# A change to a kernel

A Trainium2 kernel in Tile for eight cores. Each change is traced through the code before it is run; then its result is given, and at the end why.

## The inputs

From the reference program:

~~~python
kernel_name = 'mk_seq_postln_d1_jaxref_r4_cd425a'
~~~

The reference program's inputs, by name, type and shape, before any split over the cores:

~~~text
L0_attn_x: bfloat16 [8, 512, 256]
L0_attn_ln_w: bfloat16 [2, 256]
L0_attn_ln_b: bfloat16 [2, 256]
L0_attn_in_proj_w: bfloat16 [2, 1160, 256]
L0_attn_conv_w: bfloat16 [2, 640, 4]
L0_attn_conv_b: bfloat16 [2, 640]
L0_attn_dt_bias: bfloat16 [2, 8]
L0_attn_A_log: bfloat16 [2, 8]
L0_attn_D: bfloat16 [2, 8]
L0_attn_rms_w: bfloat16 [2, 512]
L0_attn_out_proj_w: bfloat16 [2, 256, 512]
L0_ffn_gate_w: bfloat16 [256, 8]
L0_ffn_gate_b: bfloat16 [8]
L0_ffn_w1: bfloat16 [8, 256, 2048]
L0_ffn_b1: bfloat16 [8, 2048]
L0_ffn_w2: bfloat16 [8, 1024, 256]
L0_ffn_b2: bfloat16 [8, 256]
~~~

## The kernel

This version passes the check below. Parts that the changes do not touch are left out, as marked.

~~~python
import concourse.bass as bass
from concourse import mybir
from concourse import replica_groups as rg
F32 = mybir.dt.float32
F16 = mybir.dt.float16
BF16 = mybir.dt.bfloat16
ALU = mybir.AluOpType
ACT = mybir.ActivationFunctionType
EPS = 1e-5
CAP = 192
PRIO = 400
def input_shard_spec():
    return {"L0_attn_x": (("core_a", "core_b", "hbm"), None, None)}
def kernel(tc, ins, outs):
    nc = tc.nc
    V, S, G, T = nc.vector, nc.scalar, nc.gpsimd, nc.tensor
    out = outs[0]
    P = 128
    x_d = ins["L0_attn_x"]
    from contextlib import ExitStack
    with ExitStack() as es:
        cst = es.enter_context(tc.sbuf_pool(name="cst", bufs=1))
# ... lines 23 to 26 left out
        wk2 = aes.enter_context(tc.sbuf_pool(name="wk2", bufs=2))
        wk4 = aes.enter_context(tc.sbuf_pool(name="wk4", bufs=4))
        wk3 = aes.enter_context(tc.sbuf_pool(name="wk3", bufs=3))
        psM = aes.enter_context(tc.psum_pool(name="psM", bufs=2))
        psE = aes.enter_context(tc.psum_pool(name="psE", bufs=2))
        psS = aes.enter_context(tc.psum_pool(name="psS", bufs=1))
        xb = cst.tile([P, 4, 256], BF16, name="xb")
        nc.sync.dma_start(xb[:], x_d[0].rearrange("(c p) d -> p c d", p=P))
        wn, wdt, won = [], [], []
        rows = aw.tile([26, P], BF16, name="rows")
        cwr = aw.tile([10, 512], BF16, name="cwr")
        dtbr = aw.tile([1, 16], BF16, name="dtbr")
        AD = aw.tile([P, 2, 16], BF16, name="AD")
        def load_w(l):
            w_d = ins["L0_attn_in_proj_w"]
            wn.append(wp.tile([P, 9, 256], BF16, name=f"wn{l}"))
            wdt.append(wp.tile([8, 256], BF16, name=f"wdt{l}"))
            won.append(wp.tile([P, 2, 512], BF16, name=f"won{l}"))
            nc.sync.dma_start(wn[l][:, 4:9, :], w_d[l, 512:1152, :].rearrange("(j p) d -> p j d", p=P))
            nc.sync.dma_start(wdt[l][:], w_d[l, 1152:1160, :])
            nc.sync.dma_start(wn[l][:, 0:4, :], w_d[l, 0:512, :].rearrange("(j p) d -> p j d", p=P))
            nc.sync.dma_start(won[l][:], ins["L0_attn_out_proj_w"][l].rearrange("(j p) d -> p j d", p=P))
# ... lines 49 to 58 left out
        gwb = cst.tile([P, 2, 8], BF16, name="gwb")
        nc.sync.dma_start(gwb[:], ins["L0_ffn_gate_w"][:, :].rearrange("(k p) e -> p k e", p=P))
        gbb = cst.tile([1, 8], BF16, name="gbb")
        nc.sync.dma_start(gbb[:], ins["L0_ffn_gate_b"][:].rearrange("(o e) -> o e", o=1))
        b1b = cst.tile([P, P], BF16, name="b1b")
        nc.sync.dma_start(b1b[:], ins["L0_ffn_b1"][:, :].rearrange("e (j p) -> (e j) p", p=P))
        b2b = cst.tile([8, 256], BF16, name="b2b")
        nc.sync.dma_start(b2b[:], ins["L0_ffn_b2"][:, :])
        w1s, w2s = [], []
        def load_expert(e, pool):
            w = pool.tile([P, 2, 2048], BF16, name=f"w1_{e}")
            nc.sync.dma_start(w[:], ins["L0_ffn_w1"][e].rearrange("(k p) f -> p k f", p=P))
            w1s.append(w)
            w = pool.tile([P, 8, 256], BF16, name=f"w2_{e}")
            nc.sync.dma_start(w[:], ins["L0_ffn_w2"][e].rearrange("(k p) f -> p k f", p=P))
            w2s.append(w)
# ... lines 75 to 77 left out
        wz = cst.tile([P, 256], F16, name="wz")
        V.memset(wz[:], 1.0)
        ones = cst.tile([P, P], F16, name="ones")
        V.memset(ones[:], 1.0)
        nhalf = cst.tile([P, 4], F32, name="nhalf")
        V.memset(nhalf[:], -0.5)
        epsT = cst.tile([P, 1], F32, name="epsT")
        V.memset(epsT[:], EPS)
        def sel(nm, op, pat, base, cm, dt=F16):
            t = cst.tile([P, P], dt, name=nm)
            G.affine_select(out=t[:], in_=ones[:], pattern=pat, compare_op=op, fill=0.0, base=base, channel_multiplier=cm)
            return t
# ... lines 90 to 94 left out
        iotai = cst.tile([P, CAP], mybir.dt.int32, name="iotai")
        G.iota(iotai[:], pattern=[[1, CAP]], base=1, channel_multiplier=0)
        iota = cst.tile([P, CAP], F16, name="iota")
        G.tensor_copy(iota[:], iotai[:])
        gw = cst.tile([P, 2, 8], F16, name="gw")
        G.tensor_copy(gw[:], gwb[:])
        b1 = cst.tile([P, 8, 16], F32, name="b1")
        b2 = cst.tile([8, 256], F16, name="b2")
        G.tensor_copy(b2[:], b2b[:])
        vec = aw.tile([P, 26], F32, name="vec")
        cwf = aw.tile([P, 4, 10], F32, name="cwf")
        Aneg = aw.tile([P, 16], F32, name="Aneg")
        Dp = aw.tile([P, 2, 4], F32, name="Dp")
        BTs = []
        for i in range(2):
            t = aw.tile([P, 256], F16, name=f"BT{i}")
# ... lines 111 to 113 left out
        for l in range(2):
            t = aw.tile([P, 5, 516], F16, name=f"pre{l}")
            V.memset(t[:, :, 0:4], 0.0)
            pres.append(t)
        WT = [aw.tile([P, 2, 1160], F16, name=f"WT{l}") for l in range(2)]
        WoT = [aw.tile([P, 4, 256], F16, name=f"WoT{l}") for l in range(2)]
        dconv = [aw.tile([P, 5, 4, P], F16, name=f"dconv{l}") for l in range(2)]
        dD = [aw.tile([P, 4, P], F16, name=f"dD{l}") for l in range(2)]
        def warm(ps, n, rhs=None):
            for _ in range(n):
                T.matmul(ps[:, 256:512], wz[:, 0:128], wz[:] if rhs is None else rhs, start=False, stop=True, skip_group_check=True)
        def prep_vec():
            ps = psM.tile([P, 26], BF16, name="mm", tag="mm")
            T.transpose(ps[:], rows[:], identb[0:26, 0:26])
            V.tensor_copy(vec[:], ps[:])
        def prep_cw():
            ps = psM.tile([P, 4, 10], BF16, name="mm", tag="mm")
            for k in range(4):
                T.transpose(ps[:, k, :], cwr[:].rearrange("r (p k) -> r k p", k=4)[:, k, :], identb[0:10, 0:10])
            V.tensor_copy(cwf[:], ps[:])
        def prep_b1():
            ps = psM.tile([P, P], BF16, name="mm", tag="mm")
            T.transpose(ps[:], b1b[:], identb[:])
            V.tensor_copy(b1[:].rearrange("p e j -> p (e j)"), ps[:])
        def prep_AD():
            S.activation(Aneg[:], AD[:, 0, :], ACT.Exp)
            G.tensor_scalar(Aneg[:], Aneg[:], -1.0, None, ALU.mult)
            for l in range(2):
                for hh in range(2):
                    G.tensor_copy(Dp[64 * hh:64 * hh + 64, l, :], AD[64 * hh:64 * hh + 64, 1, :].rearrange("p (l q two) -> p l q two", l=2, two=2)[:, l, :, hh])
        def prep_xbc(l):
            for k in range(2):
                ps = psM.tile([P, 5, P], BF16, name="mm", tag="mm")
                for j in range(5):
                    T.transpose(ps[:, j, :], wn[l][:, 4 + j, k * P:(k + 1) * P], identb[:])
                S.copy(WT[l][:, k, 512:1152], ps[:].rearrange("p a b -> p (a b)"))
            ps = psM.tile([P, 2, 8], BF16, name="mm", tag="mm")
            for k in range(2):
                T.transpose(ps[:, k, :], wdt[l][:, k * P:(k + 1) * P], identb[0:8, 0:8])
            S.copy(WT[l][:, :, 1152:1160], ps[:])
        def prep_z(l):
            for k in range(2):
                ps = psM.tile([P, 4, P], BF16, name="mm", tag="mm")
                for j in range(4):
                    T.transpose(ps[:, j, :], wn[l][:, j, k * P:(k + 1) * P], identb[:])
                S.copy(WT[l][:, k, 0:512], ps[:].rearrange("p a b -> p (a b)"))
        def prep_o(l):
            ps = psM.tile([P, 4, 256], BF16, name="mm", tag="mm")
            for j in range(4):
                for m in range(2):
                    T.transpose(ps[:, j, m * P:(m + 1) * P], won[l][:, m, j * P:(j + 1) * P], identb[:])
            for j in range(4):
                V.tensor_scalar(WoT[l][:, j, :], ps[:, j, :], vec[:, 18 + 4 * l + j:19 + 4 * l + j], None, ALU.mult)
        def prep_dconv(l, eng):
            for j in (4, 0, 1, 2, 3):
                for k in range(4):
                    eng.tensor_scalar(dconv[l][:, j, k, :], ident[:], cwf[:, k, 5 * l + j:5 * l + j + 1], None, ALU.mult)
        def prep_dD(l, eng):
            for j in range(4):
                eng.tensor_scalar(dD[l][:, j, :], ident[:], Dp[:, l, j:j + 1], None, ALU.mult)
        x1T = cst.tile([P, 2, 512], F16, name="x1T")
        hn = [cst.tile([P, 4, 256], F32, name=f"hn{l}") for l in range(2)]
        hx = cst.tile([P, 4, 256], F32, name="hx")
        hs = [xb, hn[0]]
        res = [xb, hx]
        x1h = cst.tile([P, 4, 256], F16, name="x1h")
        Ps0 = cst.tile([P, 4, 2 * CAP], F16, name="Ps0")
        xg0 = cst.tile([P, 2, 2 * CAP], F16, name="xg0")
        gmv = cst.tile([P, 4, 2], F32, name="gmv")
        grs = cst.tile([P, 4], F32, name="grs")
        lg = cst.tile([P, 4, 8], F32, name="lg")
        m8 = cst.tile([P, 4, 8], F32, name="m8")
        mk = cst.tile([P, 4, 8], F16, name="mk")
        posm = cst.tile([P, 4, 8], F32, name="posm")
        posB = cst.tile([P, 4, 8], F32, name="posB")
        st = {}
        def ln2(src, c0, dst, tag, pool):
            bs = sm.tile([P, 2, 6], F32, name="bs" + tag)
            mv = sm.tile([P, 2, 2], F32, name="mv" + tag)
            rs = sm.tile([P, 2], F32, name="rs" + tag)
            def stat(c):
                def f():
                    V.bn_stats(bs[:, c, :], src[:, c0 + c, :])
                    V.bn_aggr(mv[:, c, :], bs[:, c, :])
                return f
            def norm():
                if pool:
                    V.tensor_scalar(rs[:], mv[:, :, 1], EPS, None, ALU.add)
                    G.tensor_tensor(rs[:], rs[:], nhalf[:, 0:2], ALU.pow)
                else:
                    S.activation(rs[:], mv[:, :, 1], ACT.Ln, bias=epsT[:])
                    S.activation(rs[:], rs[:], ACT.Exp, scale=-0.5)
                for c in range(2):
                    V.tensor_scalar(dst(c), src[:, c0 + c, :], mv[:, c, 0:1], rs[:, c:c + 1], ALU.subtract, ALU.mult)
            return stat(0), stat(1), norm
        def A_steps(l, g):
            D = st[(l, g)] = {}
# ... lines 211 to 213 left out
            def l0():
                u = D["u"] = wk2.tile([P, 2, 256], F16, name="u")
                lns.extend(ln2(hs[l], c0, lambda c: u[:, c, :], "a", (l, g) == (1, 1)))
                lns[0]()
            def l1():
                lns[1]()
            def l2():
                lns[2]()
            def a0():
                l0()
                l1()
                l2()
            def a1():
                uT = D["uT"] = wk2.tile([P, 2, 256], F16, name="uT")
                pst = hps.tile([P, 4, 2, P], F16, name=hpt, tag=hpt)
# ... lines 229 to 241 left out
            def a2():
                pst = psS.tile([P, 512], F32, name="sm", tag="sm")
                ps = pst[:, 0:16].rearrange("p (c h) -> p c h", c=2)
                if (l, g) == (1, 0):
                    warm(pst, 4)
                for c in range(2):
                    T.matmul(ps[:, c, :], ones[0:1, :], dtbr[:, 8 * l:8 * l + 8], start=(c == 0), stop=False, skip_group_check=True)
                    for k in range(2):
                        T.matmul(ps[:, c, :], D["uT"][:, k, c * P:(c + 1) * P], WT[l][:, k, 1152:1160], start=False, stop=(k == 1), skip_group_check=True)
                D["pdt"] = ps
            def a2s():
                ps = D["pdt"]
                ab = sm.tile([P, 2, 8], F32, name="ab")
# ... lines 255 to 257 left out
                dt = D["dt"] = wk2.tile([P, 2, 8], F32, name="dt")
                V.scalar_tensor_tensor(dt[:], ps, 0.0, ab[:], ALU.max, ALU.add)
                dA = sm.tile([P, 2, 8], F32, name="dA")
                V.tensor_tensor(dA[:], dt[:], Aneg[:, 8 * l:8 * l + 8].unsqueeze(1).broadcast_to([P, 2, 8]), ALU.mult)
                dAh = D["dAh"] = wk2.tile([P, 2, 8], F16, name="dAh")
                V.tensor_scalar(dAh[:], dA[:], -30000.0, None, ALU.max)
                Wt = D["Wt"] = [wk3.tile([P, 8, P], F16, name="Wt") for _ in range(2)]
                for c in range(2):
                    for eng, o in ((V, slice(0, 4)), (V if (l, g, c) == (1, 1, 0) else G, slice(4, 8))):
                        eng.tensor_tensor(Wt[c][:, o], tri_inc[:].unsqueeze(1).broadcast_to([P, 4, P]),
                                          dAh[:, c, o].unsqueeze(2).broadcast_to([P, 4, P]), ALU.mult)
            def a3(js):
                def f():
                    ps = hps.tile([P, 2, 256], F32, name=hpt, tag=hpt)
                    n = len(js)
                    for i, j in enumerate(js):
                        for k in range(2):
                            T.matmul(ps[:, i, :], WT[l][:, k, 512 + j * P:512 + (j + 1) * P], D["uT"][:, k, :], start=(i == 0 and k == 0), stop=(k == 1), skip_group_check=True)
                    (S.copy if js[0] == 0 or l == 1 else V.tensor_copy)(pres[l][:, js[0]:js[0] + n, 4 + 256 * g:260 + 256 * g], ps[:, 0:n, :])
                return f
            def a4():
                ps = psS.tile([P, 2, 8], F32, name="sm", tag="sm")
                T.matmul(ps[:].rearrange("p c h -> p (c h)"), tri_gt[:], D["dAh"][:].rearrange("p c h -> p (c h)"), start=True, stop=True)
                de = D["de"] = wk2.tile([P, 2, 8], F16, name="de")
                S.activation(de[:], ps[:], ACT.Exp)
                D["L"] = [wk4.tile([P, 8, P], F16, name="L") for _ in range(2)]
                D["E"] = wk2.tile([P, 2, 4, P], F16, name="E")
                D["El"] = wk2.tile([P, 2, 4, 1], F32, name="El")
            def a5(c, q):
                def f():
                    ps = psE.tile([P, 4, P], F32, name="pe", tag="pe")
                    T.matmul(ps[:], tri_gt[:], D["Wt"][c][:, 4 * q:4 * q + 4, :], start=True, stop=True)
                    S.activation(D["L"][c][:, 4 * q:4 * q + 4, :], ps[:], ACT.Exp)
                return f
            def a5e(c):
                def f():
                    ps = psE.tile([P, 4, P], F32, name="pe", tag="pe")
                    for hh in range(2):
                        T.matmul(ps[64 * hh:64 * hh + 64], ones[:, 0:64], D["Wt"][c][:].rearrange("p (q two) t -> p q two t", two=2)[:, :, hh, :], start=True, stop=True, skip_group_check=True)
                    S.activation(D["E"][:, c], ps[:], ACT.Exp)
                    S.activation(D["El"][:, c], ps[:, :, P - 1:P], ACT.Exp)
                return f
            def a6(js):
                def f():
                    if js[0] == 4:
                        D["xT"] = wk2.tile([P, 4, 256], F16, name="xT")
                        D["CC"] = wk2.tile([P, 256], F16, name="CC")
                        D["BT"] = BTs[g]
                    ps = psE.tile([P, 2, 256], F32, name="pe", tag="pe") if js[0] == 2 and (l == 0 or g == 1) else psM.tile([P, 2, 256], F32, name="mm", tag="mm")
                    for i, j in enumerate(js):
                        for k in range(4):
                            T.matmul(ps[:, i, :], dconv[l][:, j, k, :], pres[l][:, j, 256 * g + 1 + k:256 * g + 257 + k], start=(i == 0 and k == 0), stop=(k == 3), skip_group_check=True)
                    for i, j in enumerate(js):
                        cb = vec[:, 5 * l + j:5 * l + j + 1]
                        if j < 4:
                            S.activation(D["xT"][:, j, :], ps[:, i, :], ACT.Silu, bias=cb)
                        else:
                            S.activation(D["BT"][0:64, :], ps[0:64, i, :], ACT.Silu, bias=cb[0:64])
                            S.activation(D["CC"][64:128, :], ps[64:128, i, :], ACT.Silu, bias=cb[64:128])
                            (G if (l, g) == (1, 0) else V).tensor_copy(D["CC"][0:64, :], D["CC"][64:128, :])
                return f
            def a7(jp):
                def f():
                    if jp == 0:
                        D["zs"] = wk2.tile([P, 4, 256], F16, name="zs")
                    ps = psM.tile([P, 2, 256], F32, name="mm", tag="mm")
                    for i in range(2):
                        j = 2 * jp + i
                        for k in range(2):
                            T.matmul(ps[:, i, :], WT[l][:, k, j * P:(j + 1) * P], D["uT"][:, k, :], start=(i == 0 and k == 0), stop=(k == 1), skip_group_check=True)
                    S.activation(D["zs"][:, 2 * jp:2 * jp + 2, :], ps[:], ACT.Silu)
                return f
            def hp(f):
                def g():
                    with tc.high_priority(offset=PRIO):
                        f()
                return g
            H = dict(ln=hp(a0), ln0=hp(l0), ln1=hp(l1), ln2=hp(l2), uT=hp(a1), dt=hp(a2), sp=hp(a2s), p4=a3((4,)), p01=a3((0, 1)), p23=a3((2, 3)), de=a4)
            C = dict(L=[a5(0, 0), a5(0, 1), a5(1, 0), a5(1, 1)], E=[a5e(0), a5e(1)], bc=a6((4,)), x=[a6((0, 1)), a6((2, 3))], z=[a7(0), a7(1)])
            return H, C
        def B_pre(l, g):
            D = st[(l, g)]
            def p0():
                px = psS.tile([P, 2, 4, P], F16, name="px", tag="px")
                for cc in range(2):
                    for j in range(4):
                        T.transpose(px[:, cc, j, :], D["xT"][:, j, cc * P:cc * P + P], ident[:])
                pb = psM.tile([P, 2, P], F16, name="mm", tag="mm") if (l, g) == (0, 1) else psS.tile([P, 2, P], F16, name="pbt", tag="py" if (l, g) == (1, 0) else "sm")
                for cc in range(2):
                    T.transpose(pb[:, cc, :], D["BT"][:, cc * P:cc * P + P], ident[:])
                xdt = D["xdt"] = wk2.tile([P, 2, 8, 64], F16, name="xdt")
                Bt = D["Bt"] = wk2.tile([P, 2, 64], F16, name="Bt")
                (V.tensor_copy if (l, g) == (1, 0) else S.copy)(Bt[:], pb[:, :, 0:64])
                D["xdd"] = []
                for cc in range(2):
                    V.tensor_tensor(xdt[:, cc], px[:, cc].rearrange("p a (b q) -> p (a b) q", q=64),
                                    D["dt"][:, cc, :].unsqueeze(2).broadcast_to([P, 8, 64]), ALU.mult)
                    if 2 * g + cc < 3:
                        xdd = wk2.tile([P, 8, 64], F16, name="xdd")
                        G.tensor_tensor(xdd[:], xdt[:, cc], D["de"][:, cc, :].unsqueeze(2).broadcast_to([P, 8, 64]), ALU.mult)
                        D["xdd"].append(xdd)
            def p1a():
                for cc in range(2):
                    if 2 * g + cc > 0:
                        (V if g == 1 else G).tensor_tensor(D["E"][:, cc], D["E"][:, cc], D["CC"][:, cc * P:cc * P + P].unsqueeze(1).broadcast_to([P, 4, P]), ALU.mult)
            def p1b():
                pg = psE.tile([P, 2, P], F32, name="pe", tag="pe") if g == 1 else psS.tile([P, 2, P], F32, name="pg", tag="pb")
                for cc in range(2):
                    T.matmul(pg[:, cc, :], D["BT"][:, cc * P:cc * P + P], D["CC"][:, cc * P:cc * P + P], start=(cc == 0), stop=True, skip_group_check=True)
                Gm = wk2.tile([P, 2, P], F16, name="Gm")
                V.tensor_tensor(Gm[:], pg[:], tri_inc[:].unsqueeze(1).broadcast_to([P, 2, P]), ALU.mult)
                D["Gm"], D["M"] = Gm, []
            def pm(cc):
                def f():
                    M = wk2.tile([P, 8, P], F16, name="M")
                    V.tensor_tensor(M[:], D["L"][cc][:], D["Gm"][:, cc, :].unsqueeze(1).broadcast_to([P, 8, P]), ALU.mult)
                    D["M"].append(M)
                    if (l, g, cc) == (0, 1, 0):
                        fil = psE.tile([P, 512], F32, name="pe", tag="pe")
                        for _ in range(6):
                            T.matmul(fil[:, 0:256], wz[:, 0:P], M[:, 0:2, :], start=True, stop=True, skip_group_check=True)
                return f
            def p1():
                p1a()
                p1b()
                pm(0)()
                pm(1)()
            return [p0, p1, p1a, p1b, pm(0), pm(1)]
        def B_steps(l, g, cc):
            D = st[(l, g)]
            c = 2 * g + cc
            cs = slice(cc * P, cc * P + P)
            R = {}
            def b2():
                py = R["py"] = (psE.tile([P, 4, P], F32, name="pe", tag="pe") if (g, cc) == (1, 1) else psS.tile([P, 4, P], F32, name="py", tag="py"))
                for q in range(4):
                    T.matmul(py[:, q, :], dD[l][:, q, :], D["xT"][:, q, cs], start=(q == 0), stop=False, skip_group_check=True)
                if c > 0:
                    S0 = st[(l, "S")]
                    for h in range(8):
                        o = slice((h % 2) * 64, (h % 2) * 64 + 64)
                        T.matmul(py[o, h // 2, :], S0[o, h // 2, :], D["E"][o, cc, h // 2, :], start=False, stop=False, skip_group_check=True)
            def b3():
                py = R["py"]
                for h in range(8):
                    o = (h % 2) * 64
                    T.matmul(py[o:o + 64, h // 2, :], D["xdt"][:, cc, h, :], D["M"][cc][:, h, :], start=False, stop=True, skip_group_check=True)
                if cc == 0:
                    D["yz"] = wk2.tile([P, 4, 256], F16, name="yz")
                def state():
                    if c < 3:
                        pS = psS.tile([P, 4, 64], F32, name="pb", tag="pb")
                        for hh in range(2):
                            T.matmul(pS[64 * hh:64 * hh + 64], D["Bt"][:, cc, :], D["xdd"][cc][:].rearrange("p (q two) x -> p q two x", two=2)[:, :, hh, :], start=True, stop=True, skip_group_check=True)
                        Sn = wk2.tile([P, 4, 64], F16, name="Sn")
                        if c == 0:
                            V.tensor_copy(Sn[:], pS[:])
                        else:
                            tmp = wk2.tile([P, 4, 64], F32, name="tmp")
                            (G if (l, g) == (1, 1) else V).tensor_tensor(tmp[:], st[(l, "S")][:], D["El"][:, cc].broadcast_to([P, 4, 64]), ALU.mult)
                            V.tensor_tensor(Sn[:], pS[:], tmp[:], ALU.add)
                        st[(l, "S")] = Sn
                def prod():
                    V.tensor_tensor(D["yz"][:, :, cs], py[:], D["zs"][:, :, cs], ALU.mult)
                    sq = R["sq"] = wk2.tile([P, 4, P], BF16, name="sq")
                    if (l, g) == (1, 1):
                        S.activation(sq[:], D["yz"][:, :, cs], ACT.Square)
                    else:
                        V.tensor_tensor(sq[:], D["yz"][:, :, cs], D["yz"][:, :, cs], ALU.mult)
                for f in ((prod, state) if (l, g) == (1, 1) else (state, prod)):
                    f()
            def b4():
                pqt = psS.tile([P, 512], F32, name="sm", tag="sm")
                pq = pqt[:, 0:1]
                if (l, g) == (1, 1):
                    warm(pqt, 2)
                for j in range(4):
                    T.matmul(pq, R["sq"][:, j, :], ones[:, 0:1], start=(j == 0), stop=(j == 3), skip_group_check=True)
                rr = sm.tile([P, 1], F32, name="rr")
                if c > 1 or (l, c) == (0, 1):
                    S.activation(rr[:], pq, ACT.Ln, scale=1.0 / 512.0, bias=epsT[:])
                    S.activation(rr[:], rr[:], ACT.Exp, scale=-0.5)
                else:
                    V.tensor_scalar(rr[:], pq, 1.0 / 512.0, EPS, ALU.mult, ALU.add)
                    G.tensor_tensor(rr[:], rr[:], nhalf[:, 0:1], ALU.pow)
                R["rr"] = rr
            def b5():
                rr = R["rr"]
                po = psS.tile([P, 256], F32, name="pb", tag="pb")
                for j in range(4):
                    T.matmul(po[:], D["yz"][:, j, cs], WoT[l][:, j, :], start=(j == 0), stop=(j == 3))
                V.scalar_tensor_tensor(hn[l][:, c, :], po[:], rr[:], res[l][:, c, :], ALU.mult, ALU.add)
                if l == 0 and c < 3:
                    G.tensor_tensor(hx[:, c, :], hn[0][:, c, :], xb[:, c, :], ALU.add)
            def b45():
                b4()
                b5()
            return [b2, b3, b45, b4, b5]
        def G_steps(c):
            ya = hn[1][:, c, :]
            def ga():
                bs = sm.tile([P, 6], F32, name="gbs")
                V.bn_stats(bs[:], ya)
                V.bn_aggr(gmv[:, c, :], bs[:])
                S.activation(grs[:, c:c + 1], gmv[:, c, 1:2], ACT.Ln, bias=epsT[:])
                S.activation(grs[:, c:c + 1], grs[:, c:c + 1], ACT.Exp, scale=-0.5)
            def gb():
                V.tensor_scalar(x1h[:, c, :], ya, gmv[:, c, 0:1], grs[:, c:c + 1], ALU.subtract, ALU.mult)
            def g1():
                ps = psE.tile([P, 8, P], F16, name="pe", tag="pe")
                for k in range(5 if c < 2 else 8):
                    T.transpose(ps[:, 7, :], ident[:], ident[:])
                for k in range(2):
                    T.transpose(ps[:, k, :], x1h[:, c, k * P:(k + 1) * P], ident[:])
                S.copy(x1T[:, :, c * P:(c + 1) * P], ps[:, 0:2, :])
                pgt = psM.tile([P, 512], F32, name="mm", tag="mm")
                pg = pgt[:, 0:8]
                T.matmul(pg, ones[0:1, :], gbb[:], start=True, stop=False, skip_group_check=True)
                warm(pgt, 3)
                if c == 3:
                    warm(pgt, 3, mk[:, 1, :].unsqueeze(1).broadcast_to([P, 32, 8]))
                    warm(pgt, 2, x1h[:, 2, :])
                for k in range(2):
                    T.matmul(pg, x1T[:, k, c * P:(c + 1) * P], gw[:, k, :], start=False, stop=(k == 1), skip_group_check=True)
                st[("pg", c)] = pg
            def g2():
                pg = st[("pg", c)]
                V.max(m8[:, c, :], pg)
                V.tensor_scalar(mk[:, c, :], pg, m8[:, c, 1:2], None, ALU.is_ge)
                if c < 2:
                    V.tensor_copy(lg[:, c, :], pg)
            def g3():
                ppt = psS.tile([P, 512], F32, name="px", tag="px")
                pp = ppt[:, 0:8]
                if c < 2:
                    warm(ppt, 2)
                for i in range(c):
                    T.matmul(pp, ones[:], mk[:, i, :], start=(i == 0), stop=False, skip_group_check=True)
                T.matmul(pp, tri_lt[:], mk[:, c, :], start=(c == 0), stop=True, skip_group_check=True)
                V.scalar_tensor_tensor(posm[:, c, :], pp, 1.0, mk[:, c, :], ALU.add, ALU.mult)
            def g4():
                if c < 2:
                    g3()
                for i in range(2):
                    V.tensor_scalar(Ps0[:, c, i * CAP:(i + 1) * CAP], iota[:], posm[:, c, i:i + 1], None, ALU.is_equal)
                if c == 0:
                    st["gat"] = [psS.tile([P, 512], F32, name="py", tag="py"), psS.tile([P, 512], F32, name="pb", tag="pb")]
                for k in range(2):
                    T.matmul(st["gat"][k][:, 0:2 * CAP], x1h[:, c, k * P:(k + 1) * P], Ps0[:, c, :], start=(c == 0), stop=(c == 3), skip_group_check=True)
                if c == 3:
                    fin = psE.tile([P, 512], F32, name="pe", tag="pe")
                    for n, rhs in ((8, mk[:, 3, :].unsqueeze(1).broadcast_to([P, 16, 8])), (5, Ps0[:, 3, 0:P])):
                        for _ in range(n):
                            T.matmul(fin[:, 0:P], wz[:, 0:P], rhs, start=True, stop=True, skip_group_check=True)
                if c == 3:
                    silu_set()
                    V.tensor_copy(xg0[:, 0, :], st["gat"][0][:, 0:2 * CAP])
                    S.copy(xg0[:, 1, :], st["gat"][1][:, 0:2 * CAP])
                if c > 1:
                    V.tensor_copy(lg[:, c, :], st[("pg", c)])
                if c == 3:
                    V.tensor_copy(posB[:], posm[:])
            return dict(a=ga, b=gb, t=g1, m=g2, s=g3, p=g4)
        def merge(a, b):
            i = 0
            for n, f in enumerate(a):
                f()
                while i < len(b) and (i + 1) * len(a) <= (n + 1) * len(b):
                    b[i]()
                    i += 1
            for f in b[i:]:
                f()
        def exp_set():
            nc.scalar.preload_act_table_set("natural_log_exp_and_others")
        def silu_set():
            nc.scalar.preload_act_table_set("silu_and_others")
        def run(*fs):
            for f in fs:
                f()
        order = tc.manual_schedule(engines={mybir.EngineType.Activation})
        with order:
            (H0, C0), (H1, C1) = A_steps(0, 0), A_steps(0, 1)
            wps = psS.tile([P, 512], F32, name="py", tag="py")
            T.matmul(wps[:], ones[:], wz[:, 0:1].broadcast_to([P, 512]), start=True, stop=True, skip_group_check=True)
            warm(wps, 18)
            H0["ln"]()
            warm(wps, 6, st[(0, 0)]["u"][:, 0, :])
            prep_vec()
            prep_cw()
            H1["ln"]()
            H0["uT"]()
            warm(wps, 6, st[(0, 0)]["uT"][:, 0, :])
            prep_AD()
            prep_xbc(0)
            run(H0["dt"], H0["sp"], H0["p4"], H0["p01"], H0["p23"], H0["de"])
            prep_dconv(0, V)
            prep_dD(0, V)
            run(H1["uT"], *C0["L"][:2], H1["dt"], H1["sp"], *C0["L"][2:], *C0["E"], H1["p4"], H1["p01"], H1["p23"], H1["de"])
            prep_z(0)
            prep_o(0)
            run(*C1["L"], *C1["E"], silu_set, C0["bc"], *C0["x"], *C0["z"])
            Bp, B0, B1 = B_pre(0, 0), B_steps(0, 0, 0), B_steps(0, 0, 1)
            run(Bp[1], Bp[0], C1["bc"], B0[0], C1["x"][0], B0[1], C1["x"][1], B0[2], *C1["z"], exp_set)
            (H2, C2), (H3, C3) = A_steps(1, 0), A_steps(1, 1)
            Bp, B2, B3 = B_pre(0, 1), B_steps(0, 1, 0), B_steps(0, 1, 1)
            with tc.manual_schedule(engines={mybir.EngineType.DVE}):
                run(B1[0], Bp[2], B1[1], H2["ln0"], Bp[3], B1[2], H2["ln1"], Bp[4], H2["ln2"], Bp[5], Bp[0])
            prep_xbc(1)
            prep_dconv(1, V)
            prep_dD(1, V)
            run(H2["uT"], B2[0], H2["dt"], H2["sp"], B2[1], H2["p4"], H2["p01"], H2["p23"], H2["de"], B2[2], *B3[:2])
            B1 = B3
            prep_z(1)
            prep_o(1)
            run(*C2["L"][:3], B1[2], C2["L"][3], *C2["E"], silu_set)
            Bp, B0, B1 = B_pre(1, 0), B_steps(1, 0, 0), B_steps(1, 0, 1)
            def fill():
                fil = psS.tile([P, 512], F32, name="px", tag="px")
                for _ in range(4):
                    T.matmul(fil[:, 0:256], wz[:, 0:P], wz[:], start=True, stop=True, skip_group_check=True)
            with tc.manual_schedule(engines={mybir.EngineType.PE, mybir.EngineType.DVE}):
                run(H3["ln"], C2["bc"], C2["x"][0], fill, H3["uT"], fill, C2["x"][1], C2["z"][0], H3["dt"], Bp[1], C2["z"][1])
                run(Bp[0], exp_set, H3["sp"], B0[0], H3["p4"], H3["p01"], H3["p23"], H3["de"], B0[1])
            G.tensor_tensor(hx[:, 3, :], hn[0][:, 3, :], xb[:, 3, :], ALU.add)
            run(*C3["L"], *C3["E"], silu_set, C3["bc"], B0[2], *B1[:2], *C3["x"])
            prep_b1()
            Bp3, B2, B3 = B_pre(1, 1), B_steps(1, 1, 0), B_steps(1, 1, 1)
            Gs = [G_steps(c) for c in range(4)]
            run(B1[2], Bp3[0], *C3["z"], exp_set)
            run(Bp3[1], Gs[0]["a"])
            G0, G1, G2, G3 = Gs
            with tc.manual_schedule(engines={mybir.EngineType.DVE}):
                run(B2[0], B2[1], G1["a"], G0["b"], B3[0], G1["b"], G0["t"], B3[1], G0["m"], B2[3], G1["t"], B2[4], B3[3], G2["a"], G1["m"], B3[4],
                    G3["a"], G2["b"], G0["p"], G3["b"], G2["t"], G3["t"], G1["p"], G2["m"], G3["m"], G2["s"], G2["p"], G3["s"], G3["p"])
        aes.close()
        wk = es.enter_context(tc.sbuf_pool(name="moe", bufs=1))
        wk2 = es.enter_context(tc.sbuf_pool(name="moe2", bufs=2))
        wk3 = es.enter_context(tc.sbuf_pool(name="moe3", bufs=4))
        psH = es.enter_context(tc.psum_pool(name="psH", bufs=4))
# ... lines 597 to 600 left out
        Ps = [Ps0] + [wk.tile([P, 4, 2 * CAP], F16, name=f"Ps{p}") for p in range(1, 4)]
        Pw = [wk.tile([P, 4, 2 * CAP], F16, name=f"Pw{p}") for p in range(4)]
        def slots(p):
            for c in range(4):
                for i in range(2):
                    e = 2 * p + i
                    V.tensor_scalar(Ps[p][:, c, i * CAP:(i + 1) * CAP], iota[:], posB[:, c, e:e + 1], None, ALU.is_equal)
        def wslots(p):
            for c in range(4):
                for i in range(2):
                    e = 2 * p + i
                    G.tensor_scalar(Pw[p][:, c, i * CAP:(i + 1) * CAP], iota[:], posB[:, c, e:e + 1], Wg[:, c, e:e + 1], ALU.is_equal, ALU.mult)
        acct = [psO.tile([P, 2, 256], F32, name=f"acc{g}") for g in range(2)]
        acc = [acct[c // 2][:, c % 2, :] for c in range(4)]
        xgs, pts, ats, yws = {}, {}, {}, {}
        def gather(p):
            xg = wk2.tile([P, 2, 2 * CAP], F16, name="xg")
            for k in range(2):
                ps = psG.tile([P, 2 * CAP], F32, name="gt", tag="gt")
                for c in range(4):
                    T.matmul(ps[:], x1h[:, c, k * P:(k + 1) * P], Ps[p][:, c, :], start=(c == 0), stop=(c == 3))
                (V.tensor_copy if k == 0 else S.copy)(xg[:, k, :], ps[:])
            xgs[p] = xg
        def ptrans(p):
            pt = wk2.tile([P, 3, 4, P], F16, name="pt")
            for hf in range(2):
                ps = psG.tile([P, 6, P], F16, name="gt", tag="gt")
                for i in range(6):
                    b, c = divmod(hf * 6 + i, 4)
                    T.transpose(ps[:, i, :], Pw[p][:, c, b * P:(b + 1) * P], ident[:])
                (V.tensor_copy if hf == 0 else S.copy)(pt[:].rearrange("p b c t -> p (b c) t")[:, hf * 6:hf * 6 + 6, :], ps[:])
            pts[p] = pt
        def w1(p, i, fs):
            e = 2 * p + i
            if p not in ats:
                ats[p] = wk2.tile([P, 8, 2 * CAP], BF16, name="at")
            o = slice(i * CAP, (i + 1) * CAP)
            for f in fs:
                ps = psH.tile([P, 2, CAP], F32, name="h", tag="h")
                for g in range(2):
                    col = (1 - g) * 1024 + f * P
                    for k in range(2):
                        T.matmul(ps[:, g, :], w1s[e][:, k, col:col + P], xgs[p][:, k, o], start=(g == 0 and k == 0), stop=(k == 1), skip_group_check=True)
                sg = wk3.tile([P, CAP], BF16, name="sg")
                S.activation(sg[:], ps[:, 0, :], ACT.Silu, bias=b1[:, e, 8 + f:9 + f])
                V.scalar_tensor_tensor(ats[p][:, f, o], ps[:, 1, :], b1[:, e, f:f + 1], sg[:], ALU.add, ALU.mult)
        def w2(p, last=False):
            yw = wk2.tile([P, 3, 256], BF16, name="yw")
            at = ats[p]
            for b in range(3):
                ps = psH.tile([P, 256], F32, name="y", tag="h")
                if b == 1:
                    for i in range(2):
                        for f in range(8):
                            T.matmul(ps[64 * i:64 * i + 64, :], at[:, f, P + 64 * i:P + 64 * i + 64], w2s[2 * p + i][:, f, :],
                                     start=(f == 0), stop=(f == 7), skip_group_check=True)
                else:
                    for f in range(8):
                        T.matmul(ps[:], at[:, f, b * P:(b + 1) * P], w2s[2 * p + b // 2][:, f, :], start=(f == 0), stop=(f == 7))
                (V.tensor_copy if b == 1 else S.copy)(yw[:, b, :], ps[:])
            yws[p] = yw
        def scatter(p):
            order = [(b, c) for b in range(3) for c in range(4)]
            if p == 3:
                order = [(0, 0), (0, 1), (1, 0), (1, 1), (0, 2), (2, 0), (2, 1), (0, 3), (1, 2), (1, 3), (2, 2), (2, 3)]
            for b, c in order:
                T.matmul(acc[c], pts[p][:, b, c, :], yws[p][:, b, :], start=False, stop=(p == 3 and b == 2), skip_group_check=True)
        with tc.manual_schedule(engines={mybir.EngineType.PE, mybir.EngineType.Activation, mybir.EngineType.Pool}):
            xgs[0] = xg0
            for c in range(4):
                T.matmul(acc[c], ident[:], x1h[:, c, :], start=(c % 2 == 0), stop=False, skip_group_check=True)
            mid = sm.tile([P, 4, 1], F32, name="mid")
            V.tensor_tensor(mid[:], m8[:, :, 0:1], m8[:, :, 1:2], ALU.add)
            ex = sm.tile([P, 4, 8], F32, name="ex")
            V.scalar_tensor_tensor(ex[:], mid[:].broadcast_to([P, 4, 8]), -0.5, lg[:], ALU.mult, ALU.add)
            S.activation(ex[:], ex[:], ACT.Tanh)
            V.tensor_scalar(ex[:], ex[:], 0.5, 0.5, ALU.mult, ALU.add)
            Wg = sm.tile([P, 4, 8], F32, name="Wg")
            V.tensor_tensor(Wg[:], ex[:], mk[:], ALU.mult)
            Wgh = sm.tile([P, 4, 8], F16, name="Wgh")
            V.tensor_copy(Wgh[:], Wg[:])
            ppt = psG.tile([P, 512], F32, name="pp", tag="gt")
# ... lines 683 to 685 left out
            mxf = sm.tile([P, 1], F32, name="mxf")
            V.tensor_reduce(mxf[:], pp, mybir.AxisListType.X, ALU.max)
            mxi = sm.tile([P, 1], mybir.dt.int32, name="mxi")
# ... lines 689 to 691 left out
            pwt = psG.tile([8, 4, P], F16, name="pwt", tag="gt")
# ... lines 693 to 695 left out
            WgT = sm.tile([8, 4, P], F16, name="WgT")
# ... lines 697 to 719 left out
            with tc.If(over > CAP):
                Wov = wk.tile([P, 4, 8], F32, name="Wov")
                V.tensor_scalar(Wov[:], posm[:], float(CAP), None, ALU.is_gt)
                V.tensor_tensor(Wov[:], Wov[:], Wg[:], ALU.mult)
                for e in range(8):
                    for c in range(4):
                        at = wk.tile([P, 8, P], BF16, name="ato")
                        for f in range(8):
                            ps = psH.tile([P, 2, P], F32, name="h", tag="h")
# ... lines 729 to 732 left out
                            sg = wk3.tile([P, P], BF16, name="sg")
                            S.activation(sg[:], ps[:, 0, :], ACT.Silu, bias=b1[:, e, 8 + f:9 + f])
                            V.scalar_tensor_tensor(at[:, f, :], ps[:, 1, :], b1[:, e, f:f + 1], sg[:], ALU.add, ALU.mult)
                        ps = psH.tile([P, 256], F32, name="y", tag="h")
                        for f in range(8):
                            T.matmul(ps[:], at[:, f, :], w2s[e][:, f, :], start=(f == 0), stop=(f == 7))
                        yo = wk.tile([P, 256], F32, name="yo")
# ... lines 740 to 742 left out
        obs = [wk.tile([P, 256], BF16, name=f"ob{c}") for c in range(4)]
        every = [wk.tile([P, 8, 256], BF16, name=f"every{c}") for c in range(4)]
        bs, mv, rs = ([wk.tile([P, n], F32, name=f"o{t}{c}") for c in range(4)] for n, t in ((6, "bs"), (2, "mv"), (1, "rs")))
        with tc.manual_schedule(engines={mybir.EngineType.DVE, mybir.EngineType.Activation}):
# ... lines 747 to 755 left out
        with tc.collective(replica_groups=[list(range(8))], shared_outs=[t[:] for t in every], sems=4) as cc:
            for arm in tc.SwitchCoreId([mybir.EngineType.Pool, mybir.EngineType.SP, mybir.EngineType.Activation], n=128):
# ... lines 758 to 763 left out
                if rank == 0:
                    total = sum(rg.get_dma_mask_from_physical(rg.logical_to_physical_core_id(base + r), root.phys).bit_count() for r in range(8))
                    for c in range(4):
                        cc.wait_inc(cc.sems[c], total, acquire=[every[c][:]])
                        (nc.sync if c % 2 == 0 else nc.scalar).dma_start(out=o_d[:, :, c, :], in_=every[c][:])
~~~

## The check

Each version is built for the chip and then run in the instruction-level simulator with its race detector on. The run must end, and the outputs must be finite and agree with the reference within bounds. A version can fail by a data race, a semaphore race, a deadlock, NaN or inf, wrong values, a read of memory that it has not written, or a refusal by the build. The simulator fills memory that was never written with NaN and refuses most reads of bytes that still belong to an earlier tile. Tile gives a tile its slot at its first write; tiles of one tag take their slots in the order in which the code first writes them, while other ready work may be reordered; a deadlock over slots is found when the kernel is built. The race detector takes semaphore waits and drains, with what follows from them, as order. Queue order serves between TensorE's matmuls and transposes, except in the row-tile case below; on another engine it does not order a compute instruction's write after an earlier compute instruction's read, whatever the distance. It also counts as data races, when nothing orders them, two engines on one PSUM bank and 32-partition quadrant, reads included; two matmuls from different row tiles of one tiling mode into one bank and quadrant; and two Pool instructions in which different Q7 cores both read or both write the same 16 partitions, the cores being counted from each operand's start partition. A wait on an engine's compute instruction covers its earlier compute instructions. Most reads of SBUF or PSUM bytes last written under another tensor's name are refused, padding included.

## Change 1, to the kernel above

~~~diff
--- before.py
+++ after.py
@@ -337,29 +337,40 @@
             return H, C
         def B_pre(l, g):
             D = st[(l, g)]
-            def p0():
-                px = psS.tile([P, 2, 4, P], F16, name="px", tag="px")
+            def p0t():
+                px = D["px"] = psS.tile([P, 2, 4, P], F16, name="px", tag="px")
                 for cc in range(2):
                     for j in range(4):
                         T.transpose(px[:, cc, j, :], D["xT"][:, j, cc * P:cc * P + P], ident[:])
                 pb = psM.tile([P, 2, P], F16, name="mm", tag="mm") if (l, g) == (0, 1) else psS.tile([P, 2, P], F16, name="pbt", tag="py" if (l, g) == (1, 0) else "sm")
                 for cc in range(2):
                     T.transpose(pb[:, cc, :], D["BT"][:, cc * P:cc * P + P], ident[:])
-                xdt = D["xdt"] = wk2.tile([P, 2, 8, 64], F16, name="xdt")
+                D["xdt"] = wk2.tile([P, 2, 8, 64], F16, name="xdt")
                 Bt = D["Bt"] = wk2.tile([P, 2, 64], F16, name="Bt")
                 (V.tensor_copy if (l, g) == (1, 0) else S.copy)(Bt[:], pb[:, :, 0:64])
                 D["xdd"] = []
-                for cc in range(2):
+            def px_(cc):
+                def f():
+                    xdt, px = D["xdt"], D["px"]
                     V.tensor_tensor(xdt[:, cc], px[:, cc].rearrange("p a (b q) -> p (a b) q", q=64),
                                     D["dt"][:, cc, :].unsqueeze(2).broadcast_to([P, 8, 64]), ALU.mult)
                     if 2 * g + cc < 3:
                         xdd = wk2.tile([P, 8, 64], F16, name="xdd")
                         G.tensor_tensor(xdd[:], xdt[:, cc], D["de"][:, cc, :].unsqueeze(2).broadcast_to([P, 8, 64]), ALU.mult)
                         D["xdd"].append(xdd)
-            def p1a():
-                for cc in range(2):
+                return f
+            def p0():
+                p0t()
+                px_(0)()
+                px_(1)()
+            def pe_(cc):
+                def f():
                     if 2 * g + cc > 0:
                         (V if g == 1 else G).tensor_tensor(D["E"][:, cc], D["E"][:, cc], D["CC"][:, cc * P:cc * P + P].unsqueeze(1).broadcast_to([P, 4, P]), ALU.mult)
+                return f
+            def p1a():
+                pe_(0)()
+                pe_(1)()
             def p1b():
                 pg = psE.tile([P, 2, P], F32, name="pe", tag="pe") if g == 1 else psS.tile([P, 2, P], F32, name="pg", tag="pb")
                 for cc in range(2):
@@ -382,7 +393,7 @@
                 p1b()
                 pm(0)()
                 pm(1)()
-            return [p0, p1, p1a, p1b, pm(0), pm(1)]
+            return [p0, p1, p1a, p1b, pm(0), pm(1), p0t, px_(0), px_(1), pe_(0), pe_(1)]
         def B_steps(l, g, cc):
             D = st[(l, g)]
             c = 2 * g + cc
@@ -397,35 +408,38 @@
                     for h in range(8):
                         o = slice((h % 2) * 64, (h % 2) * 64 + 64)
                         T.matmul(py[o, h // 2, :], S0[o, h // 2, :], D["E"][o, cc, h // 2, :], start=False, stop=False, skip_group_check=True)
-            def b3():
+            def b3m():
                 py = R["py"]
                 for h in range(8):
                     o = (h % 2) * 64
                     T.matmul(py[o:o + 64, h // 2, :], D["xdt"][:, cc, h, :], D["M"][cc][:, h, :], start=False, stop=True, skip_group_check=True)
                 if cc == 0:
                     D["yz"] = wk2.tile([P, 4, 256], F16, name="yz")
-                def state():
-                    if c < 3:
-                        pS = psS.tile([P, 4, 64], F32, name="pb", tag="pb")
-                        for hh in range(2):
-                            T.matmul(pS[64 * hh:64 * hh + 64], D["Bt"][:, cc, :], D["xdd"][cc][:].rearrange("p (q two) x -> p q two x", two=2)[:, :, hh, :], start=True, stop=True, skip_group_check=True)
-                        Sn = wk2.tile([P, 4, 64], F16, name="Sn")
-                        if c == 0:
-                            V.tensor_copy(Sn[:], pS[:])
-                        else:
-                            tmp = wk2.tile([P, 4, 64], F32, name="tmp")
-                            (G if (l, g) == (1, 1) else V).tensor_tensor(tmp[:], st[(l, "S")][:], D["El"][:, cc].broadcast_to([P, 4, 64]), ALU.mult)
-                            V.tensor_tensor(Sn[:], pS[:], tmp[:], ALU.add)
-                        st[(l, "S")] = Sn
-                def prod():
-                    V.tensor_tensor(D["yz"][:, :, cs], py[:], D["zs"][:, :, cs], ALU.mult)
-                    sq = R["sq"] = wk2.tile([P, 4, P], BF16, name="sq")
-                    if (l, g) == (1, 1):
-                        S.activation(sq[:], D["yz"][:, :, cs], ACT.Square)
+            def b3():
+                b3m()
+                state()
+                prod()
+            def state():
+                if c < 3:
+                    pS = psS.tile([P, 4, 64], F32, name="pb", tag="pb")
+                    for hh in range(2):
+                        T.matmul(pS[64 * hh:64 * hh + 64], D["Bt"][:, cc, :], D["xdd"][cc][:].rearrange("p (q two) x -> p q two x", two=2)[:, :, hh, :], start=True, stop=True, skip_group_check=True)
+                    Sn = wk2.tile([P, 4, 64], F16, name="Sn")
+                    if c == 0:
+                        V.tensor_copy(Sn[:], pS[:])
                     else:
-                        V.tensor_tensor(sq[:], D["yz"][:, :, cs], D["yz"][:, :, cs], ALU.mult)
-                for f in ((prod, state) if (l, g) == (1, 1) else (state, prod)):
-                    f()
+                        tmp = wk2.tile([P, 4, 64], F32, name="tmp")
+                        (G if (l, g) == (1, 1) else V).tensor_tensor(tmp[:], st[(l, "S")][:], D["El"][:, cc].broadcast_to([P, 4, 64]), ALU.mult)
+                        V.tensor_tensor(Sn[:], pS[:], tmp[:], ALU.add)
+                    st[(l, "S")] = Sn
+            def prod():
+                py = R["py"]
+                V.tensor_tensor(D["yz"][:, :, cs], py[:], D["zs"][:, :, cs], ALU.mult)
+                sq = R["sq"] = wk2.tile([P, 4, P], BF16, name="sq")
+                if (l, g) == (1, 1):
+                    S.activation(sq[:], D["yz"][:, :, cs], ACT.Square)
+                else:
+                    V.tensor_tensor(sq[:], D["yz"][:, :, cs], D["yz"][:, :, cs], ALU.mult)
             def b4():
                 pqt = psS.tile([P, 512], F32, name="sm", tag="sm")
                 pq = pqt[:, 0:1]
@@ -441,24 +455,29 @@
                     V.tensor_scalar(rr[:], pq, 1.0 / 512.0, EPS, ALU.mult, ALU.add)
                     G.tensor_tensor(rr[:], rr[:], nhalf[:, 0:1], ALU.pow)
                 R["rr"] = rr
-            def b5():
-                rr = R["rr"]
-                po = psS.tile([P, 256], F32, name="pb", tag="pb")
+            def b5p():
+                po = R["po"] = psS.tile([P, 256], F32, name="pb", tag="pb")
                 for j in range(4):
                     T.matmul(po[:], D["yz"][:, j, cs], WoT[l][:, j, :], start=(j == 0), stop=(j == 3))
+            def b5h():
+                rr, po = R["rr"], R["po"]
                 V.scalar_tensor_tensor(hn[l][:, c, :], po[:], rr[:], res[l][:, c, :], ALU.mult, ALU.add)
                 if l == 0 and c < 3:
                     G.tensor_tensor(hx[:, c, :], hn[0][:, c, :], xb[:, c, :], ALU.add)
+            def b5():
+                b5p()
+                b5h()
             def b45():
                 b4()
                 b5()
-            return [b2, b3, b45, b4, b5]
+            return [b2, b3, b45, b4, b5, b3m, state, prod, b5p, b5h]
         def G_steps(c):
             ya = hn[1][:, c, :]
             def ga():
                 bs = sm.tile([P, 6], F32, name="gbs")
                 V.bn_stats(bs[:], ya)
                 V.bn_aggr(gmv[:, c, :], bs[:])
+            def gr():
                 S.activation(grs[:, c:c + 1], gmv[:, c, 1:2], ACT.Ln, bias=epsT[:])
                 S.activation(grs[:, c:c + 1], grs[:, c:c + 1], ACT.Exp, scale=-0.5)
             def gb():
@@ -517,7 +536,7 @@
                     V.tensor_copy(lg[:, c, :], st[("pg", c)])
                 if c == 3:
                     V.tensor_copy(posB[:], posm[:])
-            return dict(a=ga, b=gb, t=g1, m=g2, s=g3, p=g4)
+            return dict(a=ga, r=gr, b=gb, t=g1, m=g2, s=g3, p=g4)
         def merge(a, b):
             i = 0
             for n, f in enumerate(a):
@@ -579,16 +598,15 @@
                 run(H3["ln"], C2["bc"], C2["x"][0], fill, H3["uT"], fill, C2["x"][1], C2["z"][0], H3["dt"], Bp[1], C2["z"][1])
                 run(Bp[0], exp_set, H3["sp"], B0[0], H3["p4"], H3["p01"], H3["p23"], H3["de"], B0[1])
             G.tensor_tensor(hx[:, 3, :], hn[0][:, 3, :], xb[:, 3, :], ALU.add)
+            prep_b1()
             run(*C3["L"], *C3["E"], silu_set, C3["bc"], B0[2], *B1[:2], *C3["x"])
-            prep_b1()
             Bp3, B2, B3 = B_pre(1, 1), B_steps(1, 1, 0), B_steps(1, 1, 1)
-            Gs = [G_steps(c) for c in range(4)]
-            run(B1[2], Bp3[0], *C3["z"], exp_set)
-            run(Bp3[1], Gs[0]["a"])
-            G0, G1, G2, G3 = Gs
-            with tc.manual_schedule(engines={mybir.EngineType.DVE}):
-                run(B2[0], B2[1], G1["a"], G0["b"], B3[0], G1["b"], G0["t"], B3[1], G0["m"], B2[3], G1["t"], B2[4], B3[3], G2["a"], G1["m"], B3[4],
-                    G3["a"], G2["b"], G0["p"], G3["b"], G2["t"], G3["t"], G1["p"], G2["m"], G3["m"], G2["s"], G2["p"], G3["s"], G3["p"])
+            G0, G1, G2, G3 = [G_steps(c) for c in range(4)]
+            with tc.manual_schedule(engines={mybir.EngineType.PE, mybir.EngineType.DVE}):
+                run(G0["a"], C3["z"][0], B1[3], Bp3[9], Bp3[3], C3["z"][1], Bp3[6], exp_set, G0["r"], Bp3[4], B2[0], Bp3[7], B1[4], Bp3[10],
+                    B2[5], B2[7], Bp3[5], B2[6], B2[3], B2[8], Bp3[8], B3[0], B2[9], B3[5], B3[7], B3[3], B3[8], G0["b"], G1["a"], G1["r"], G0["t"],
+                    G2["a"], G2["r"], B3[9], G3["a"], G3["r"], G1["b"], G1["t"], G0["m"], G3["b"], G2["b"], G1["m"], G2["t"], G3["t"], G0["p"], G1["p"],
+                    G2["m"], G3["m"], G2["s"], G2["p"], G3["s"], G3["p"])
         aes.close()
         wk = es.enter_context(tc.sbuf_pool(name="moe", bufs=1))
         wk2 = es.enter_context(tc.sbuf_pool(name="moe2", bufs=2))
~~~

### Trace

1. Hunks in order.
- B_pre: `p0` is split into `p0t` (transposes into `px` and `pb`, `Bt` copy) and `px_(cc)` (`xdt`, `xdd`). `p1a` is split into `pe_(cc)`. `px` is now kept in `D["px"]`.
- Return of B_pre: indices 6 to 10 are p0t, px_(0), px_(1), pe_(0), pe_(1).
- B_steps: `b3` is split into `b3m`, `state`, `prod`. `b5` is split into `b5p` (PE into tag `pb`) and `b5h` (DVE). Indices 5 to 9 are b3m, state, prod, b5p, b5h.
- G_steps: the two ACT instructions leave `ga` for `gr`, key `r`.
- Main: `prep_b1` (tag `mm`) moves ahead of the C3 line. The last attention stretch is reordered under PE and DVE manual order, with ACT manual outside.

2. Do the split functions still compute the same for the older callers? `p0` calls p0t, px_(0), px_(1): same instructions, same order. `p1a` is likewise unchanged. `b3` now always runs `state()` then `prod()`; the old order was prod first only for (1, 1). No (1, 1) caller of `b3` remains, since the new list uses B2[5], B2[7], B2[6] and B3[5], B3[7]. `state` and `prod` are defined below `b3` but looked up at the call. `prod` fetches `py = R["py"]` itself. These names are closed.

3. Every G step still gets its `grs`? The list has G0["r"], G1["r"], G2["r"], G3["r"], each after its "a". The matching "b" comes later: G0["b"] after G0["r"], G1["b"] after G1["r"], and G3["b"], G2["b"] after both. `grs` is written before it is read.

4. Chunk 2 values (B2, l=1, g=1, cc=0). b2 reads `S0 = st[(l, "S")]`, `D["E"][o, cc]` and `D["xT"]`. `E[:, 0]` is multiplied by CC in Bp3[9], ahead of B2[0]. `st` at that trace point holds the state of c=1, set in B1[1], and B2[6] replaces it later. b3m (B2[5]) reads `D["xdt"][:, 0]` from Bp3[7] and `D["M"][0]` from Bp3[4], both earlier. `D["M"] = []` is set in Bp3[3]. `D["xdd"]` is set in Bp3[6], appended in Bp3[7] (2*1+0=2 < 3) and read in B2[6]. `Bt` comes from Bp3[6]. `zs` needs both C3 z steps, and both precede B2[7]. All writers precede their readers.

5. Chunk 3 (cc=1). Could b2 run with the wrong state or an unmultiplied E? B3[0] follows B2[6], so `S0` is the c=2 `Sn`; Bp3[10] has multiplied `E[:, 1]`. Bp3[8] writes `xdt[:, 1]` and Bp3[5] appends `M[1]`, ahead of B3[5]. `yz` is created in B2[5] because `cc == 0`, before B3[7]. `state` is not called for c=3, where `if c < 3` would make it empty. Values agree.

6. Chunk 1 leftovers. B1[3] is b4 and reads `R["sq"]` from B1[1]. B1[4] is b5 and reads `rr` and the (1, 0) `yz`, which has another slot than the (1, 1) `yz` of wk2 with two buffers. It writes `hn[1][:, 1, :]` ahead of G1["a"]. G0["a"] reads `hn[1][:, 0, :]` from B0[2], run on the line above. G2["a"] follows B2[9], and G3["a"] follows B3[9].

7. Could a one-buffer psS tag close a cycle now that PE, DVE and ACT orders are fixed? All three orders are the trace order, so a cycle needs a tile whose last reader is traced after the next tile's first write in the same slot.
- `sm`: B1[3] pqt is read by DVE in the same step; Bp3[6] pbt is read by `S.copy` there; B2[3] and B3[3] are read by Ln there.
- `pb`: B1[4] po is read in the same step. B2[6] pS is read by the `Sn` add. B2[8] po is read in B2[9], before B3[8]; that one is read in B3[9], before G0["p"] allocates `gat`.
- `py`: B2[0] is read in B2[7]; next is `gat[0]`.
- `px`: Bp3[6] is held until Bp3[8]; the next is ppt in G0["p"]. `fill` used the tag earlier and has no consumers.
No reader lies after the next claim.

8. Two-buffer tags. `pe`: pg (Bp3[3]) is read at once; py of c=3 spans B3[0] to B3[7], and no `pe` tile falls between. Then the g1 tiles, each read by its own `S.copy`. `mm`: z0 and z1 are drained by Silu. G0["t"] and G1["t"] then hold both slots. G0["m"] follows G1["t"] and reads pg(0) with its `lg` copy, freeing a slot. G1["m"] frees the other before G2["t"], G3["t"]. pg(2) and pg(3) are held until their "p" steps, and no further `mm` tile follows. Slots close here too.

9. SBUF rings: `M` has two slots; the (1, 0) pair is last read in B0[1] and B1[1], before Bp3[4] and Bp3[5]. `xdd` of c=2 takes the slot of c=0, read in B0[1]. `Sn` of c=2 takes that of c=0, last read by B1's b2 and state. `rr`: B1[3] to B1[4], B2[3] to B2[9], B3[3] to B3[9] do not overlap, so the unprinted buffer count of `sm` does not matter.

10. prep_b1 moved: `b1b` is loaded far above and `b1` is read only in the MoE part. In tag `mm` it comes before C3["bc"] and x[0] instead of after them. The copy is a free DVE instruction after the closed manual block and depends on nothing in the later one. The count of tiles ahead of z0 is unchanged.

11. Stale accumulation by `warm` (start=False)? By the Trainium skill's PSUM page, such a matmul adds where the bit is set and overwrites elsewhere. In b4 it runs first in a `sm` tile after pbt, then after pqt: the sequence of `sm` tiles (B1 b4, pbt, B2 b4, B3 b4) is the one the old list gave. In g3 ppt follows px as before. In g1 `start=True` comes first and clears the bank's bits. Its columns 256:512 are never read. G3["t"] uses `mk[:, 1, :]` and `x1h[:, 2, :]`, written by G1["m"] and G2["b"], both earlier.

12. Open accumulation groups: py of c=2 is started in B2[0] and continued in B2[5], with B1[4]'s `start=True` between. That clears only its own bank (tag `pb`). The py of c=3 sits in psE while no other `pe` tile starts. The two `gat` tiles are separate banks. Operands on the engines are unchanged; Pool still gets only SBUF (`tmp`, `xdd`, `rr`).

13. Unsynchronised access? b5p/b5h and p0t/px_ pass through tracked tiles, so the PE write to DVE read still gets its wait, and a same-bank overlap of two engines is serialised inside a tile. ACT tables: the z Silus and `Bt` copy precede exp_set; Ln, Exp and Square follow, and silu_set stays in G3["p"].

14. Weighing: nothing printed fails. The riskiest access is b2 of chunk 3 reading the state and `E[:, 1]` after the split; B2[6] and Bp3[10], placed ahead of B3[0], close it. The left-out part of A_steps and the `sm` pool line remain unseen but untouched. The forecast is a pass.

Verdict before the run: it passes the check (chance of passing: 87 in 100).

### Result

The version passed the check.

## Why change 1 passed

A near version deadlocked:

~~~text
concourse.bass_interp.DeadlockException: Deadlock detected!
Tile mm_1559 (needed by I-1560, InstMatmult from kernel.py::494) is waiting for a slot of tag 'mm' (without tag= or offset=, a tile's tag is its name) of pool 'psM' (bufs=2); all of that tag's slots are held by mm_1516, mm_1540.
If the tiles on a line above must be live at the same time, raise bufs= for their tag or give some of them another tag.
Core 0, ins I-1561, InstMatmult from kernel.py::124 deadlocked waiting for instruction I-1560, InstMatmult from kernel.py::494 to start in instruction I-1561
[cut]
~~~

From that version to this one:

~~~diff
--- before.py
+++ after.py
@@ -606,5 +606,5 @@
                 run(G0["a"], C3["z"][0], B1[3], Bp3[9], Bp3[3], C3["z"][1], Bp3[6], exp_set, G0["r"], Bp3[4], B2[0], Bp3[7], B1[4], Bp3[10],
                     B2[5], B2[7], Bp3[5], B2[6], B2[3], B2[8], Bp3[8], B3[0], B2[9], B3[5], B3[7], B3[3], B3[8], G0["b"], G1["a"], G1["r"], G0["t"],
-                    G2["a"], G2["r"], B3[9], G3["a"], G3["r"], G1["b"], G1["t"], G0["m"], G3["b"], G2["b"], G2["t"], G3["t"], G0["p"], G1["m"], G1["p"],
+                    G2["a"], G2["r"], B3[9], G3["a"], G3["r"], G1["b"], G1["t"], G0["m"], G3["b"], G2["b"], G1["m"], G2["t"], G3["t"], G0["p"], G1["p"],
                     G2["m"], G3["m"], G2["s"], G2["p"], G3["s"], G3["p"])
         aes.close()
~~~

The tightest place is tag `mm` of `psM`, two buffers, once PE and DVE both follow the written order (code). `G0["t"]` and `G1["t"]` fill both slots. For c < 2 the gate tile's last reader is the `lg` copy in `g2`; for c = 2 and 3 it is the copy in `g4`. So `G2["t"]` and `G3["t"]` get slots only once `G0["m"]` and `G1["m"]` have run, and neither may wait for work that stands behind the claim; the list has `G0["m"], G3["b"], G2["b"], G1["m"], G2["t"], G3["t"]`.

The near version differs only in placing `G1["m"]` after `G0["p"]`. There `G3["t"]` lacks a slot: the message has mm_1559 waiting on mm_1516 and mm_1540, by the order of the code the tiles of c = 1 and c = 2 (`G0["m"]` has freed that of c = 0). PE waits for the c = 1 tile, whose readers in `G1["m"]` stand on DVE behind `posm` of `G0["p"]`; that waits for matmuls of `G0["p"]`, which stand on PE behind `G3["t"]`. The cycle is found at build, so nothing reached a chip.

The placement that passed also puts the write of `mk[:, 1, :]` before `G3["t"]`'s `warm` reads it. In the near version that read came first (not run).

Rule, from code and message: in a ring of two, the old tile's last reader must not be ordered behind the instruction that claims its slot.

The trace in hindsight. The forecast was right. Step 8 decided it: it tracked the `mm` ring and named `G0["m"]` and `G1["m"]` as what frees the slots before `G2["t"]` and `G3["t"]`, the very order the near version breaks. Step 11 also noted that `mk[:, 1, :]` is written by `G1["m"]` before `G3["t"]`. Step 14 named b2 of chunk 3 as riskiest, while the near run broke at the `mm` ring. The pass settles the doubts over the one-buffer `psS` tags, at the build, and, for the simulator only, those over the chunk 3 state. The unprinted `sm` pool line was avoided by step 9's non-overlap argument rather than guessed.

To carry over. When steps are reordered under a manual order on both the producing and the reading engine, list for each small PSUM ring the step holding each tile's last reader, and check that it is written before the step that claims the slot again.
